# A change to a kernel

A Trainium2 kernel in raw Bass for eight cores. Each change is traced through the code before it is run; then its result is given, and at the end why.

## The inputs

From the reference program:

~~~python
kernel_name = 'mk_seq_preln_d1_jaxref_1024_809a32'
def setup_inputs(seed: int = 0):
    np.random.seed(seed)
    _w = jnp.asarray
    def _L0_attn_setup():
        import jax, jax.numpy as jnp
        import numpy as np
        B, T, D, H = (2, 2048, 1024, 16)
        Dh = D // H
        def _rope(q, k):
            t = q.shape[2]
            dh = q.shape[3]
            inv_freq = 1.0 / 10000.0 ** (jnp.arange(0, dh, 2, dtype=jnp.float32) / dh)
            pos = jnp.arange(t, dtype=jnp.float32)
            freqs = pos[:, None] * inv_freq[None, :]
            sin = jnp.sin(freqs)[None, None]
            cos = jnp.cos(freqs)[None, None]
            def rot(x):
                xe, xo = (x[..., ::2], x[..., 1::2])
                re = xe * cos - xo * sin
                ro = xe * sin + xo * cos
                return jnp.stack([re, ro], axis=-1).reshape(x.shape)
            return (rot(q), rot(k))
        key = jax.random.key(seed)
        k1, k2, k3 = jax.random.split(key, 3)
        s = 1.0 / np.sqrt(D)
        return {'x': jax.random.normal(k1, (B, T, D), dtype=jnp.float32), 'w_qkv': jax.random.normal(k2, (3 * D, D), dtype=jnp.float32) * s, 'b_qkv': jnp.zeros((3 * D,), dtype=jnp.float32), 'w_out': jax.random.normal(k3, (D, D), dtype=jnp.float32) * s, 'b_out': jnp.zeros((D,), dtype=jnp.float32)}
    _L0_attn_in = _L0_attn_setup()
    def _L0_ffn_setup():
        import jax, jax.numpy as jnp
        import numpy as np
        OUT_FEATURES = 512
        IN_FEATURES = 512
        def _unfold_tt(G1, G2):
            W = jnp.einsum('abcd,cefg->abefdg', G1, G2)
            return W.reshape(OUT_FEATURES, IN_FEATURES)
        key = jax.random.key(seed)
        ks = jax.random.split(key, 5)
        std = np.sqrt(2.0 / IN_FEATURES).astype(np.float32)
        x = jax.random.normal(ks[0], (8, 4096, 2 * IN_FEATURES), dtype=jnp.float32)
        G1_R = jax.random.uniform(ks[1], (1, 32, 4, 32), jnp.float32, -std, std)
        G2_R = jax.random.uniform(ks[2], (4, 16, 1, 16), jnp.float32, -std, std)
        G1_I = jax.random.uniform(ks[3], (1, 32, 4, 32), jnp.float32, -std, std)
        G2_I = jax.random.uniform(ks[4], (4, 16, 1, 16), jnp.float32, -std, std)
        bias_real = jnp.zeros((OUT_FEATURES,), jnp.float32)
        bias_imag = jnp.zeros((OUT_FEATURES,), jnp.float32)
        return {'x': x, 'G1_R': G1_R, 'G2_R': G2_R, 'G1_I': G1_I, 'G2_I': G2_I, 'bias_real': bias_real, 'bias_imag': bias_imag}
    _L0_ffn_in = _L0_ffn_setup()
    _d = {
        "L0_attn_x": _L0_attn_in["x"],
        "L0_attn_w_qkv": _L0_attn_in["w_qkv"],
        "L0_attn_b_qkv": _L0_attn_in["b_qkv"],
        "L0_attn_w_out": _L0_attn_in["w_out"],
        "L0_attn_b_out": _L0_attn_in["b_out"],
        "L0_ffn_G1_R": _L0_ffn_in["G1_R"],
        "L0_ffn_G2_R": _L0_ffn_in["G2_R"],
        "L0_ffn_G1_I": _L0_ffn_in["G1_I"],
        "L0_ffn_G2_I": _L0_ffn_in["G2_I"],
        "L0_ffn_bias_real": _L0_ffn_in["bias_real"],
        "L0_ffn_bias_imag": _L0_ffn_in["bias_imag"],
    }
    _x0 = _d["L0_attn_x"]
    _d["L0_attn_x"] = jax.random.normal(jax.random.fold_in(jax.random.key(seed), 1), (16, 2048, 1024), dtype=_x0.dtype)
    del _x0
    return _d
~~~

## The kernel

This version passes the check below. Parts that the changes do not touch are left out, as marked.

~~~python
import numpy as np
import contextlib
import ml_dtypes
import concourse.bass as bass
import concourse.mybir as mybir
from concourse.bass_utils import run_bass_kernel_spmd
F32 = mybir.dt.float32
BF16 = mybir.dt.bfloat16
AF = mybir.ActivationFunctionType
ALU = mybir.AluOpType
AX = mybir.AxisListType
NCORES = 8
D = 1024
DH = 64
NFREQ = 32
SPW = 512
EPS = 1e-5
MASKED = 30000.0
LAG = 4
NP, NPT, NX, NO, NH, NST = 3, 5, 3, 3, 2, 6
KR = 6
def _qk_perm():
    perm = np.zeros(2 * D, dtype=np.int64)
    r = 0
    for base in (0, D):
        for jb in range(4):
            for eo in (0, 1):
                for hm in range(4):
                    for i in range(NFREQ):
                        perm[r] = base + 64 * (4 * jb + hm) + 2 * i + eo
                        r += 1
    return perm
def _theta_tables(T):
    inv_freq = 1.0 / 10000.0 ** (np.arange(0, DH, 2, dtype=np.float64) / DH)
    pos = np.arange(T, dtype=np.float64)
    th = pos[None, :] * inv_freq[:, None]
    out = []
    for shift in (0.0, np.pi / 2):
        red = np.mod(th + shift + np.pi, 2 * np.pi) - np.pi
        hi = np.clip(red.astype(np.float32), -3.1415925, 3.1415925)
        out.append(np.tile(hi, (4, 1)))
    return out
def _host_consts(T):
    c = {}
    c["ident"] = np.eye(128, dtype=np.float32).astype(ml_dtypes.bfloat16)
    c["posmask"] = (np.triu(np.ones((128, 128), np.float32), k=1) * MASKED
                    ).astype(ml_dtypes.bfloat16)
    th = _theta_tables(T)
    c["th"] = np.stack([t.reshape(128, T // SPW, SPW) for t in th], axis=2
                       ).transpose(1, 0, 2, 3).copy()
    return c
def _beats(NB, TT):
    out = []
    for b in range(NB):
        for g in range(4):
            for tt in range(TT):
                nh = 4 if tt < 4 else 2 if tt < 8 else 1
                for h0 in range(0, 4, nh):
                    out.append((b, g, tt, h0, nh))
    return out
def _slot_parts(beat, i):
    b, g, tt, h0, nh = beat
    nk = 128 * (tt + 1)
    if nh == 4:
        return [(2 * i, 0, nk, 0), (2 * i + 1, 0, nk, SPW)]
    if nh == 2:
        return [(h0 + i, 0, nk, 0)]
    return [(h0, 0, 1024, 0)] if i == 0 else [(h0, 1024, nk - 1024, 0)]
NPRE = NX + NPT
NFIRST = 16
def _x_turn(n):
    return n if n < NX else n - NPT if n >= NPRE else None
def _x_before(n):
    r = _x_turn(n)
    if r is None or r < NX:
        return None
    return r - NX if r < 2 * NX else n - NX
class Plan:
    def __init__(self, NB, TT):
        self.NB, self.TT = NB, TT
        self.beats = beats = _beats(NB, TT)
        self.N = N = len(beats)
        self.first, self.last = {}, {}
        for k, (b, g, tt, h0, nh) in enumerate(beats):
            self.first.setdefault((b, g, tt), k)
            self.last[b, g, tt] = k
        self.EXP, self.JM = [], []
        self.SLOT, self.PREV = [], []
        ne = nj = at = 0
        user = [-1] * 6
        for bt in beats:
            nj += bt[4] == 1
            self.JM.append(nj)
            for i in range(2):
# ... lines 95 to 99 left out
                self.SLOT.append(SPW * at)
                self.PREV.append(max(user[at:at + need]))
                user[at:at + need] = [len(self.SLOT) - 1] * need
                at += need
        self.place()
    def place(self):
        NB, TT, N, beats = self.NB, self.TT, self.N, self.beats
        jobs = []
        where = {}
        def job(key, nominal, deadline, cost, *needs):
            jobs.append((nominal, deadline, cost, key, needs))
        def start(s):
            return self.first[s // 4, s % 4, 0] if s < 4 * NB else N
        def span_jobs(s, sp, nq, nv, dq, dv):
            b, g = s // 4, s % 4
            x = [(("XT", b, t), 1.5) for t in range(4 * sp, 4 * sp + 4)]
            for m in "QK":
                u = 8 * s + 2 * sp + (m == "K")
# ... lines 118 to 128 left out
        for s in range(4 * NB):
            b, g = s // 4, s % 4
            s0, sn = start(s), start(s + 1)
            if s == 0:
                for t in range(4):
                    job(("XT", 0, t), -60, -50, 0.7)
                span_jobs(0, 0, -50, -50, -40, -40)
                for t in range(4, 8):
                    job(("XT", 0, t), -40, -30, 0.7)
                span_jobs(0, 1, -30, -2, -8, 2)
                for t in range(8, 12):
                    job(("XT", 0, t), -6, 2, 0.7)
            span_jobs(s, 2, s0, s0 + LAG + 2, s0 + 7, s0 + 13)
            if s == 0:
                for t in range(12, 16):
                    job(("XT", 0, t), 2, 10, 0.7)
                job(("BO", 0), 24, 40, 1.75)
                job(("BO", 1), 24, 40, 1.75)
# ... lines 147 to 150 left out
            if g == 3 and b + 1 < NB:
                for t in range(TT):
                    last = ("F", 8 * s + 2 * (t // 4) + 1, 1)
                    vlast = ("V", s, t // 4, 1)
                    nom = (s0 - 16, s0 - 10, s0 + 7, s0 + 15)[t // 4] + 1.5 * (t % 4)
                    job(("XT", b + 1, t), nom, nom + 8, 0.7,
                        (last, 0.5), (vlast, 0.5))
            if g == 3:
                for t in range(TT):
                    nom = self.last[b, 3, t] + LAG + 3
                    dl = self.first[b + 1, 0, t] + LAG - 1 if b + 1 < NB else N
                    for h in range(2):
                        job(("OP", b, t, h), nom, dl, 1.95,
                            *([(("OP", b, t, 0), 0)] if h else []))
                    job(("X2", b, t), nom + 2.5, dl + 4, 0.7, (("OP", b, t, 1), 3.0),
                        *([(("FF", b, t - 1, 1), 0.5)] if t else []))
                    for h in range(2):
                        job(("FF", b, t, h), nom + 3.5, dl + 6, 1.95, (("X2", b, t), 1.0),
                            *([(("FF", b, t, 0), 0)] if h else []))
        jobs.sort(key=lambda j: j[0])
        self.fills = []
        self.at = at = {}
        self.pos = pos = where
        self.xorder = []
        self.lorder = []
        free = []
        credit = 0.0
        left = list(jobs)
        def put(k, half, key):
            at.setdefault((k, half), []).append(len(self.fills))
            pos[key] = k + 0.5 * half
            self.fills.append(key)
        def eligible(key, needs, now):
            if any(n not in pos or pos[n] + lag > now for n, lag in needs):
                return False
            if key[0] in ("XT", "OP") and (key[0] == "XT" or key[3] == 0):
                n = len(self.xorder)
                old = _x_before(n)
                if old is not None and (free[old] is None or free[old] + 2.0 > now):
                    return False
            if key[0] in ("XT", "X2") and len(self.lorder) >= NH:
                return pos[self.lorder[-NH]] + 2.0 <= now and pos[self.lorder[-1]] + 0.5 <= now
            return True
        def placed(k, half, key):
            put(k, half, key)
            now = k + 0.5 * half
            if key[0] == "XT":
                self.xorder.append(key)
                free.append(now - 0.5)
            if key[0] == "OP" and key[3] == 0:
                self.xorder.append(key[:3])
                free.append(None)
            if key[0] == "FF" and key[3] == 1:
                free[self.xorder.index(("OP",) + key[1:3])] = now + 2.5
            if key[0] in ("XT", "X2"):
                self.lorder.append(key[:3])
        span = []
        for bt in beats:
            b, g, tt, h0, nh = bt
            cols = 128 * (tt + 1) * nh
            span.append(max(2.3, cols / 960 + 0.3 + 0.9, cols / 1200 + 0.19 * nh + 0.9))
        tick = [0.0]
        for k in range(N + 80):
            tick += [tick[-1] + (span[k] if k < N else 3.0) / 2] * 1
            tick += [tick[-1] + (span[k] if k < N else 3.0) / 2] * 1
        def pace(h):
# ... lines 217 to 219 left out
            rate = total = 0.0
            for d in sorted(todo):
                total += todo[d]
                d2 = int(2 * d)
                if d2 > h + 120:
                    break
                if d2 > h + 1:
                    rate = max(rate, total / (tick[d2] - tick[h]))
                else:
                    rate = 1.0
            return rate
        k = -64
        while left or k < N + LAG + 1:
            for half in range(2):
                now = k + 0.5 * half
                inside = 0 <= k < N
                if inside:
                    h = 2 * k + half
                    credit += 1.04 * pace(h) * (tick[h + 1] - tick[h])
                else:
                    credit += 1.6 if k < 0 else 2.0
                q = k - LAG
                if half == 0 and 0 <= q < N and (beats[q][4] != 1 or beats[q][3] % 2):
                    put(k, 0, ("PV", q))
                credit = min(credit, 2.0 if inside else 2.5)
                here = len(at.get((k, half), []))
                for turn in range(here, 2 if inside else 99):
                    ready = [j for j in left if j[0] <= now and eligible(j[3], j[4], now)]
                    late = sorted((j for j in ready if j[1] <= now), key=lambda j: j[1])
                    soon = sorted(ready, key=lambda j: (j[1], j[0]))
                    if inside and turn > here and not late:
                        break
                    found = late[0] if late else soon[0] if soon and credit > 0 else None
                    if found is None:
                        break
                    left.remove(found)
                    placed(k, half, found[3])
                    credit -= found[2]
            k += 1
            assert k < N + 200, left[:5]
        self.K0 = min(kk for kk, _ in at) - 6
        self.K1 = k + 8
        for b in range(1, NB):
            for t in range(TT):
                assert pos["OP", b - 1, t, 1] < self.first[b, 0, t] + LAG, (b, t)
        for s in range(4 * NB):
            for sp in range(4):
                k0 = self.first[s // 4, s % 4, 4 * sp]
                assert pos["F", 8 * s + 2 * sp + 1, 1] <= k0 - 4.5 or s + sp == 0, (s, sp)
                assert pos["V", s, sp, 1] < k0 + LAG, (s, sp)
        self.num = {key: j for j, key in enumerate(self.fills)}
        self.nth = {}
        count = {}
        kind = {"F": "qe", "V": "ve", "XT": "xt", "X2": "xt", "OP": "x2", "FF": "y",
                "PV": "n", "BO": "bo"}
        for key in self.fills:
            c = kind[key[0]]
            count[c] = count.get(c, 0) + 1
            self.nth[key] = count[c]
        self.pv_of = {}
        for key in self.fills:
            if key[0] == "PV":
                q = key[1]
                self.pv_of[q] = key
                if beats[q][4] == 1:
                    self.pv_of[q - 1] = key
        self.others()
    def others(self):
        self.dve, self.act, self.pool, self.sp = {}, {}, {}, {}
        pool, sp, st, rs, ln = [], [], [], [], []
        done = {}
        for (k, half), ns in sorted(self.at.items()):
            for j in ns:
                key = self.fills[j]
                p = k + 0.5 * half
                if key[0] in ("F", "V", "XT", "X2"):
                    self.act.setdefault((k, half), []).append(key)
                if key[0] == "PV" and self.beats[key[1]][4] == 1:
                    self.act.setdefault((k, half), []).append(key)
                if key[0] in ("OP", "FF", "PV", "BO"):
                    self.dve.setdefault((k, half), []).append(key)
                if key[0] == "XT":
                    n = self.xorder.index(key)
                    st.append((p - 3.5, ("ST",) + key[1:3]))
                    (pool if n >= NFIRST else sp).append((p - 6.5, ("LD", n)))
                if key[0] == "OP" and key[3] == 0:
                    n = self.xorder.index(key[:3])
                    pool.append((p - 2.5, ("LD", n)))
                if key[0] in ("XT", "X2"):
                    rs.append((p - 2.0, ("RS",) + key))
                    ln.append((p - 1.0, ("LN",) + key))
                    if key[0] == "XT":
                        done[self.xorder.index(key)] = p - 0.5
                if key[0] == "FF" and key[3] == 1:
                    pool.append((p + 1.3, ("OUT",) + key[1:3]))
                if key[0] == "F" and key[2] == 1:
                    pool.append((p + 1.0, ("ROPE", key[1])))
                if key[0] == "V" and key[2] == 3 and key[3] == 1 and key[1] + 1 < 4 * self.NB:
                    pool.append((max(p, self.pos["F", 8 * key[1] + 7, 1]) + 1.5,
                                 ("W", key[1] + 1)))
                if key[0] == "PV" and key[1] == self.last[self.beats[key[1]][:3]]:
                    sp.append((p + 1.4, ("ON", key[1])))
        for got, where in ((st, self.dve), (rs + ln, self.act)):
            for p, key in reversed(sorted(got, key=lambda e: e[0])):
                where.setdefault((int(np.floor(p)), int(2 * p) % 2), []).insert(0, key)
        for k in range(self.N):
            sp.append((k + 1.3, ("PT", k)))
        for c in range(8):
            pool.append((6 + 1.5 * c, ("WO", c)))
        pool.append((3, ("FFLD", 0)))
        for i in range(8):
            pool.append((28 + 6 * i, ("UN", i)))
        load = {}
        for p, key in pool + sp:
            if key[0] == "LD":
                load[key[1]] = p
        for p, key in pool:
            if key[0] == "OUT":
                done[self.xorder.index(("OP",) + key[1:])] = p + 1.2
        for n in range(len(self.xorder)):
            load[n] = max(load[n], done.get(_x_before(n), -999) + 0.01,
                          load.get(n - 1, -999) + 0.001)
        pool, sp = ([(load[key[1]] if key[0] == "LD" else p, key) for p, key in order]
                    for order in (pool, sp))
        pool.sort(key=lambda e: e[0])
        sp.sort(key=lambda e: e[0])
        self.pool_order = [key for _, key in pool]
        self.sp_order = [key for _, key in sp]
        lds = [key[1] for key in self.pool_order if key[0] == "LD"]
        assert lds == sorted(lds) and lds[0] == NFIRST
        assert all(key[0] == "XT" for key in self.xorder[:NFIRST])
        lns = [key[1:] for at in sorted(self.act) for key in self.act[at] if key[0] == "LN"]
        assert lns == self.lorder, [(a, b_) for a, b_ in zip(lns, self.lorder) if a != b_][:4]
        roots = [key[1:] for at in sorted(self.act) for key in self.act[at] if key[0] == "RS"]
        assert roots == self.lorder, [(a, b_) for a, b_ in zip(roots, self.lorder) if a != b_][:4]
def build_nc(NB, T):
    TT = T // 128
    NSP = T // SPW
    P = Plan(NB, TT)
    beats, N, EXP, JM = P.beats, P.N, P.EXP, P.JM
    fills, num, nth = P.fills, P.num, P.nth
    NSTEP = 4 * NB
    nc = bass.Bass("TRN2", target_bir_lowering=False,
                   dynamic_dma_scratch_size=16384)
    d_x = nc.dram_tensor("x", [NB, T, D], F32, kind="ExternalInput").ap()
    d_w = nc.dram_tensor("wg", [4, D, 768], F32, kind="ExternalInput").ap()
    d_bcols = nc.dram_tensor("bcols", [128, 16], F32, kind="ExternalInput").ap()
    d_bv = nc.dram_tensor("bvcol", [128, 8], F32, kind="ExternalInput").ap()
    d_woutT = nc.dram_tensor("woutT", [D, D], F32, kind="ExternalInput").ap()
    d_bout = nc.dram_tensor("bout", [1, D], F32, kind="ExternalInput").ap()
    d_gg = nc.dram_tensor("cores", [2, 128, 576], F32, kind="ExternalInput").ap()
    d_fb = nc.dram_tensor("fb", [1, 1024], F32, kind="ExternalInput").ap()
    d_c = {k: nc.dram_tensor(k, list(v.shape),
                             BF16 if v.dtype == ml_dtypes.bfloat16 else F32,
                             kind="ExternalInput").ap()
           for k, v in _host_consts(T).items()}
    d_y = nc.dram_tensor("y", [NB, T, D], F32, kind="ExternalOutput").ap()
    es = contextlib.ExitStack()
    def sem(name):
        return es.enter_context(nc.semaphore(name))
    def sb(name, shape, dt=F32):
        return es.enter_context(nc.sbuf_tensor(name, shape, dt))
    with es:
        ident = sb("identS", [128, 128], BF16)
        posmask = sb("maskS", [128, 128], BF16)
        sel = [sb(f"selS{i}", [128, 128], BF16) for i in range(2)]
        biasT = sb("biasT", [128, D], BF16)
        bcols = sb("bcolsS", [128, 16])
        bvcol = sb("bvcolS", [128, 8], BF16)
        mn = sb("mnS", [128, 32])
        fac = sb("facS", [128, 16])
        part = [sb(f"partS{i}", [128, 130]) for i in range(2)]
        rcp = sb("rcpS", [128, 16])
        eps = sb("epsS", [128, 1])
        lnst = [sb(f"lnS{i}", [128, 16]) for i in range(NST)]
        c4 = sb("c4", [128, T], BF16)
        s4 = sb("s4", [128, T], BF16)
        wo = sb("woS", [128, 8 * D], BF16)
        wt = [sb(f"wtS{i}", [128, 2048], BF16) for i in range(2)]
        xT = sb("xT", [128, 8 * T], BF16)
        oT = sb("oT", [128, 8 * T], BF16)
        qS = sb("qS", [128, 4 * 2 * SPW], BF16)
        kS = sb("kS", [128, KR * 2 * SPW], BF16)
        vS = sb("vS", [128, KR * 16 * 65], BF16)
        wS = sb("wS", [128, 8 * 768], BF16)
        pS = [sb(f"pS{i}", [128, T], BF16) for i in range(NP)]
        ptS = [sb(f"ptS{i}", [128, T], BF16) for i in range(NPT)]
        onS = [sb(f"onS{i}", [128, 256], BF16) for i in range(NO)]
        xr = [sb(f"xr{i}", [128, D]) for i in range(NX)]
        xh = [sb(f"xh{i}", [128, D], BF16) for i in range(NH)]
        def xbuf(n):
            r = _x_turn(n)
            return ptS[n - NX].ap().bitcast(F32) if r is None else xr[r % NX].ap()
        x2T = sb("x2T", [128, D + 512], BF16)
        eo_f = sb("eoF", [128, 2 * SPW])
        eo_t = sb("eoT", [128, 2 * SPW])
        stg = sb("stg", [128, 2 * SPW], BF16)
        oT32 = oT.ap().bitcast(F32)
        th = [oT32[:, 1024 * s:1024 * s + 1024] for s in range(NSP)]
        un_u = oT32[:, 6144:6656]
        un_v = oT32[:, 6656:6720]
        un_p = oT32[:, 6720:7232]
        un_a = oT32[:, 7232:7744]
        bo_f = oT32[0:1, 5120:6144]
        sc = es.enter_context(nc.psum_tensor("sc", [128, 3 * 1024], F32))
        gb = [es.enter_context(nc.psum_tensor(f"gb{i}", [128, SPW], F32)) for i in range(2)]
        s_c, s_b, s_w, s_wo, s_g, s_fl = map(sem, ("s_c", "s_b", "s_w", "s_wo", "s_g", "s_fl"))
        s_th = [sem(f"s_th{s}") for s in range(NSP)]
        s_xl = [sem(f"s_xl{i}") for i in range(NX)]
        s_xp = [sem(f"s_xp{i}") for i in range(NPT)]
        s_x = [sem(f"s_xf{i}") for i in range(NX)]
        s_set, s_trig, s_un, s_wt, s_bo = map(
            sem, ("s_set", "s_trig", "s_un", "s_wt", "s_bo"))
        s_s, s_fill = sem("s_s"), sem("s_fill")
        s_qe, s_ve, s_xt, s_n, s_x2, s_y = map(
            sem, ("s_qe", "s_ve", "s_xt", "s_n", "s_x2", "s_y"))
        s_min, s_m, s_exp, s_fac, s_part, s_sum, s_rc = map(
            sem, ("s_min", "s_m", "s_exp", "s_fac", "s_part", "s_sum", "s_rc"))
        s_pt = [sem(f"s_pt{i}") for i in range(NPT)]
        s_on = [sem(f"s_on{i}") for i in range(NO)]
        s_rm, s_rp, s_rs = map(sem, ("s_rm", "s_rp", "s_rs"))
        s_bn, s_st, s_ln, s_rstd, s_xh = map(sem, ("s_bn", "s_st", "s_ln", "s_rstd", "s_xh"))
        s_out = [sem(f"s_out{i}") for i in range(NX)]
        kinds = {"F": s_qe, "V": s_ve, "XT": s_xt, "X2": s_xt, "OP": s_x2, "FF": s_y,
                 "PV": s_n, "BO": s_bo}
        def released(j):
            return kinds[fills[j][0]], nth[fills[j]]
        def slot(sl):
            return P.SLOT[sl]
        def x_loaded(n):
            r = _x_turn(n)
            if r is None:
                return s_xp[n - NX], 16
            if n < NFIRST:
                return s_x[r % NX], 16 * (r // NX + 1)
            return s_xl[r % NX], 16 * (r // NX - (NFIRST - NPT - 1 - r % NX) // NX)
        def x_load(e, n):
            kind, b, tt = P.xorder[n]
            old = _x_before(n)
            if old is not None:
                okind, ob, ott = P.xorder[old]
                if okind == "XT":
                    e.wait_ge(s_xh, P.lorder.index((okind, ob, ott)) + 1)
                else:
                    e.wait_ge(s_out[_x_turn(old) % NX], store_of[old])
            e.dma_start(out=xbuf(n), in_=d_x[b, 128 * tt:128 * tt + 128, :]
                        ).then_inc(x_loaded(n)[0], 16)
        out_count = {}
        store_of = {}
        for key in P.pool_order:
            if key[0] == "OUT":
                n = P.xorder.index(("OP",) + key[1:])
                r = _x_turn(n) % NX
                out_count[r] = out_count.get(r, 0) + 1
                store_of[n] = 16 * out_count[r]
        def rows(b, g, tt):
            return TT * (4 * b + g) + tt
        def on_landed(e, q):
            for r in range(NO):
                n = len([i for i in range(q + 1) if i % NO == r])
                if n > 0:
                    e.wait_ge(s_on[r], 16 * n)
# ... lines 482 to 488 left out
        def last_fill(s, sp):
            return max([num["F", 8 * s + 2 * sp + 1, 1], num["V", s, sp, 1]])
        block = es.enter_context(nc.Block())
        @block.sync
        def _(e):
# ... lines 494 to 505 left out
            for key in P.sp_order:
# ... lines 507 to 509 left out
                elif key[0] == "PT":
# ... lines 511 to 515 left out
                    e.wait_ge(s_exp, EXP[2 * k + 1])
                    if k >= NPT:
                        e.wait_ge(s_fill, num[P.pv_of[k - NPT]] + 1)
                    e.dma_start_transpose(
                        out=ptS[k % NPT].ap()[:, 0:w].rearrange("p (c q) -> p c q", q=128),
                        in_=pS[k % NP].ap()[:, 0:w]).then_inc(s_pt[k % NPT], 16)
                else:
                    b, g, tt, h0, nh = beats[key[1]]
# ... lines 524 to 533 left out
                    e.dma_start_transpose(
                        out=oT3[:, 2 * g:2 * g + 2, 128 * tt:128 * tt + 128],
                        in_=onS[q % NO].ap()).then_inc(s_on[q % NO], 16)
        @block.tensor
        def _(e):
# ... lines 539 to 566 left out
            def project(j, bank, u, eo):
                s, sp, m = u // 8, u // 2 % 4, u % 2
                if eo == 0:
                    if m == 0 and sp == 0:
                        e.wait_ge(s_w, 128 * (s + 1))
                    e.wait_ge(s_xt, nth["XT", s // 4, 4 * sp + 3])
                c0 = 256 * m + 128 * eo
                for c in range(8):
                    mm = e.matmul(bank[0:128, 0:SPW], w3[:, c, c0:c0 + 128],
                                  xT3[:, c, SPW * sp:SPW * sp + SPW],
                                  start=(c == 0), stop=(c == 7))
                mm.then_inc(s_fill, 1)
            def project_v(j, bank, s, sp, half):
                e.wait_ge(s_w, 128 * (s + 1))
                e.wait_ge(s_xt, nth["XT", s // 4, 4 * sp + 3])
                for t in range(2):
                    tt = 4 * sp + 2 * half + t
                    for c in range(8):
                        mm = e.matmul(bank[0:128, 256 * t:256 * t + 256],
                                      xT3[:, c, 128 * tt:128 * tt + 128],
                                      w3[:, c, 512:768],
                                      start=(c == 0), stop=(c == 7))
                mm.then_inc(s_fill, 1)
            def turn(j, bank, key):
                n = P.lorder.index(key)
                e.wait_ge(s_xh, n + 1)
                if n == 0:
                    e.wait_ge(s_c, 48)
                for c in range(8):
                    mm = e.transpose(bank.ap().bitcast(BF16)[0:128, 128 * c:128 * c + 128],
                                     xh[n % NH].ap()[:, 128 * c:128 * c + 128],
                                     ident.ap())
                mm.then_inc(s_fill, 1)
            def values(j, bank, q):
# ... lines 601 to 605 left out
                e.wait_ge(s_ve, nth["V", s, tt // 4, 1])
                for kq in sorted({kq for kq, _, _ in heads}):
                    e.wait_ge(s_pt[kq % NPT], 16 * (kq // NPT + 1))
                for n, (kq, h, c0) in enumerate(heads):
                    for c in range(tt + 1):
                        two = nh == 1
                        o = 65 * (2 * n + c // 8 if two else n)
                        mm = e.matmul(bank[0:128, o:o + 65],
                                      ptS[kq % NPT].ap()[:, 128 * (c0 + c):128 * (c0 + c) + 128],
                                      v4[:, (4 * s + c // 4) % KR, c % 4, h, :],
                                      start=(c % 8 == 0 if two else c == 0),
                                      stop=(c == tt or two and c == 7))
                mm.then_inc(s_fill, 1)
            def out_proj(j, bank, b, tt, half):
                if half == 0:
                    on_landed(e, rows(b, 3, tt))
                    e.wait_ge(s_bo, 2)
                for c in range(8):
                    e.matmul(bank[0:128, 0:SPW], oT3[:, c, 128 * tt:128 * tt + 128],
                             wo3[:, c, SPW * half:SPW * half + SPW],
                             start=(c == 0), stop=False)
                e.matmul(bank[0:128, 0:SPW], sel[0].ap(),
                         biasT.ap()[:, SPW * half:SPW * half + SPW],
                         start=False, stop=True).then_inc(s_fill, 1)
            def ffn(j, bank, b, tt, half):
                e.wait_ge(s_xt, nth["X2", b, tt])
                e.wait_ge(s_wt, 8)
                ws = (wt[0], wt[1]) if half == 0 else (wt[1], wt[0])
                for c in range(8):
                    x0 = 128 * c + (512 if c >= 4 and half == 0 else 0)
                    e.matmul(bank[0:128, 0:SPW], x2T.ap()[:, x0:x0 + 128],
                             ws[c // 4].ap()[:, SPW * (c % 4):SPW * (c % 4) + SPW],
                             start=(c == 0), stop=False)
                e.matmul(bank[0:128, 0:SPW], sel[1].ap(),
                         biasT.ap()[:, SPW * half:SPW * half + SPW],
                         start=False, stop=True).then_inc(s_fill, 1)
            def out_bias(j, bank, half):
                e.wait_ge(s_wo, 128)
                e.wait_ge(s_b, 32)
                for c in range(8):
                    mm = e.matmul(bank[0:1, 0:SPW], bvcol.ap()[:, c:c + 1],
                                  wo3[:, c, SPW * half:SPW * half + SPW],
                                  start=(c == 0), stop=(c == 7))
                mm.then_inc(s_fill, 1)
            def fill_half(k, half):
                for j in P.at.get((k, half), []):
# ... lines 652 to 657 left out
                    elif key[0] == "V":
                        project_v(j, bank, *key[1:])
                    elif key[0] in ("XT", "X2"):
                        turn(j, bank, key)
                    elif key[0] == "PV":
# ... lines 663 to 675 left out
        def _(e):
# ... lines 677 to 702 left out
                    w = parts[0][2]
                    e.tensor_reduce(m[:, i:i + 1], sc[0:128, slot(sl):slot(sl) + w],
                                    AX.X, ALU.min).then_inc(s_min, 1)
                if nh == 1 and i == 1:
                    e.wait_ge(s_min, sl + 1)
                    e.tensor_reduce(m[:, 2:3], m[:, 0:2], AX.X, ALU.min).then_inc(s_m, 1)
            def divide(key):
                nonlocal nrc, nsum
                b, g, tt, h0, nh = beats[key[1]]
                j, q = num[key], nth[key] - 1
                nh = max(nh, 2)
                first = 0 if nh == 4 else h0 // 2 * 2
                blk = rows(b, g, tt)
                two = beats[key[1]][4] == 1
                o = gb[j % 2][0:128, 0:65 * nh].rearrange("p (h w) -> p h w", h=nh)
                r = rcp.ap()[:, 4 * (q % 4):4 * (q % 4) + nh]
                if two:
                    nsum += 1
                    o = gb[j % 2][0:128, 0:260].rearrange("p (h n w) -> p h n w", h=2, n=2)[
                        :, :, 1, :]
                    e.wait_ge(s_part, 2 * nsum)
                    e.tensor_tensor(o, o, part[nsum % 2].ap().rearrange(
                        "p (h w) -> p h w", h=2), ALU.add).then_inc(s_sum, 1)
                    e.wait_ge(s_sum, nsum)
                else:
                    e.wait_ge(s_fill, j + 1)
                e.reciprocal(r.rearrange("p (h w) -> p h w", w=1), o[:, :, 64:65]
                             ).then_inc(s_rc, 1)
                nrc += 1
                if blk >= NO:
                    e.wait_ge(s_on[blk % NO], 16 * (blk // NO))
                e.wait_ge(s_rc, nrc)
                e.tensor_tensor(
                    onS[blk % NO].ap()[:, 64 * first:64 * (first + nh)].rearrange(
                        "p (h w) -> p h w", h=nh),
                    o[:, :, 0:64],
                    r.rearrange("p (h w) -> p h w", w=1).to_broadcast([128, nh, 64]),
                    ALU.mult).then_inc(s_n, 1)
            def statistics(key):
                nonlocal nbn
                n = P.lorder.index(key)
                xn = P.xorder.index(key if key[0] == "XT" else ("OP",) + key[1:])
                a = lnst[n % NST].ap()
                x = xbuf(xn)
                if key[0] == "XT":
                    e.wait_ge(*x_loaded(xn))
                else:
                    e.wait_ge(s_x2, nth["OP", key[1], key[2], 1])
                if n >= NST:
                    e.wait_ge(s_xh, n - NST + 1)
                for h in range(2):
                    e.bn_stats(a[:, 6 * h:6 * h + 6], x[:, 512 * h:512 * h + 512]
                               ).then_inc(s_bn, 1)
                    nbn += 1
                e.wait_ge(s_bn, nbn)
                e.bn_aggr(a[:, 12:14], a[:, 0:12].rearrange("p (c f) -> p c f", f=6)
                          ).then_inc(s_bn, 1)
                nbn += 1
                e.wait_ge(s_bn, nbn)
                e.tensor_scalar(a[:, 12:13], a[:, 12:13], -1.0, None, ALU.mult
                                ).then_inc(s_st, 1)
            def residual(key):
                j = num[key]
                b, tt, half = key[1:]
                xn = P.xorder.index(key[:3])
                x = xbuf(xn)[:, SPW * half:SPW * half + SPW]
                if half == 0:
                    e.wait_ge(*x_loaded(xn))
                e.wait_ge(s_fill, j + 1)
                e.tensor_tensor(x, x, gb[j % 2][0:128, 0:SPW], ALU.add).then_inc(s_x2, 1)
                if half == 1:
                    statistics(("X2", b, tt))
            def result(key):
                j = num[key]
                b, tt, half = key[1:]
                x = xbuf(P.xorder.index(("OP", b, tt)))[:, SPW * half:SPW * half + SPW]
                e.wait_ge(s_fill, j + 1)
                e.tensor_tensor(x, x, gb[j % 2][0:128, 0:SPW], ALU.add).then_inc(s_y, 1)
            def bias_row(key):
                j, half = num[key], key[1]
                e.wait_ge(s_fill, j + 1)
                e.wait_ge(s_g, 16)
                e.wait_ge(s_set, 7)
                e.tensor_tensor(biasT.ap()[0:1, SPW * half:SPW * half + SPW],
                                gb[j % 2][0:1, 0:SPW],
                                bo_f[:, SPW * half:SPW * half + SPW], ALU.add
                                ).then_inc(s_bo, 1)
            def between(k, half):
                for key in P.dve.get((k, half), []):
                    if key[0] == "PV":
                        divide(key)
                    elif key[0] == "ST":
                        statistics(("XT",) + key[1:])
                    elif key[0] == "OP":
                        residual(key)
                    elif key[0] == "FF":
                        result(key)
                    else:
                        bias_row(key)
            for k in range(P.K0, P.K1):
                for half in range(2):
                    if 0 <= k < N:
                        minimum(k, half)
                    between(k, half)
        @block.scalar
        def _(e):
            npart = 0
            def trig(s):
                e.wait_ge(s_th[s], 16)
                e.activation(out=s4.ap()[:, SPW * s:SPW * s + SPW], in_=th[s][:, 0:512],
                             func=AF.Sin).then_inc(s_trig, 1)
                e.activation(out=c4.ap()[:, SPW * s:SPW * s + SPW], in_=th[s][:, 512:1024],
                             func=AF.Sin).then_inc(s_trig, 1)
            def exponentials(k, i):
                b, g, tt, h0, nh = beats[k]
                sl = 2 * k + i
                m = mn.ap()[:, 8 * (k % 4):8 * (k % 4) + 8]
                if i == 0 and k >= NP:
                    e.wait_ge(s_pt[(k - NP) % NPT], 16 * ((k - NP) // NPT + 1))
                if nh == 1 and i == 1:
                    e.wait_ge(s_m, JM[k])
                else:
                    e.wait_ge(s_min, sl + 1)
                for h, k0, w, col in _slot_parts(beats[k], i):
                    at = k0 + (h - h0) * 128 * (tt + 1)
                    mc = 2 * i if nh == 1 else h - h0
                    e.activation(out=pS[k % NP].ap()[:, at:at + w],
                                 in_=sc[0:128, slot(sl) + col:slot(sl) + col + w],
                                 func=AF.Exp, scale=-1.0, bias=m[:, mc:mc + 1]
                                 ).then_inc(s_exp, 1)
                if nh == 1 and i == 1:
                    f = fac.ap()[:, k % 16:k % 16 + 1]
                    e.activation(out=f, in_=m[:, 0:1], func=AF.Exp, scale=-1.0,
                                 bias=m[:, 2:3]).then_inc(s_fac, 1)
            def rescale(key):
                nonlocal npart
                j, q = num[key], key[1]
                e.wait_ge(s_fac, JM[q])
                e.wait_ge(s_fill, j + 1)
                if npart >= 2:
                    e.wait_ge(s_sum, npart - 1)
                for n in range(2):
                    kq = q - 1 + n
                    e.activation(out=part[(npart + 1) % 2].ap()[:, 65 * n:65 * n + 65],
                                 in_=gb[j % 2][0:128, 130 * n:130 * n + 65], func=AF.Copy,
                                 scale=fac.ap()[:, kq % 16:kq % 16 + 1]).then_inc(s_part, 1)
                npart += 1
            def projected(key):
                j = num[key]
                u, eo = key[1:]
                g, m = u // 8 % 4, u % 2
                if (u, eo) == (2, 0):
                    for s in range(1, NSP):
                        trig(s)
                e.wait_ge(s_fill, j + 1)
                if u == 0 and eo == 0:
                    e.wait_ge(s_set, 7)
                if eo == 0 and u > 0:
                    e.wait_ge(s_rp, u)
                bc = 8 * m + 2 * g + eo
                e.activation(out=eo_f.ap()[:, SPW * eo:SPW * eo + SPW],
                             in_=gb[j % 2][0:128, 0:SPW], func=AF.Identity,
                             bias=bcols.ap()[:, bc:bc + 1],
                             scale=-0.125 if m == 0 else 1.0).then_inc(s_qe, 1)
            def valued(key):
                j = num[key]
                s, sp, half = key[1:]
                e.wait_ge(s_fill, j + 1)
                old = s - 1 if sp >= 2 else s - 2
                if old >= 0:
                    e.wait_ge(s_fill, num["PV", P.last[old // 4, old % 4, TT - 1]] + 1)
                e.activation(out=v4[:, (4 * s + sp) % KR, 2 * half:2 * half + 2, :, 0:64],
                             in_=gb[j % 2][0:128, 0:SPW].rearrange(
                                 "p (t h w) -> p t h w", t=2, h=4),
                             func=AF.Copy).then_inc(s_ve, 1)
            def turned(key):
# ... lines 879 to 882 left out
                e.wait_ge(s_fill, j + 1)
                if kind == "XT":
                    e.activation(out=xT3[:, :, 128 * tt:128 * tt + 128], in_=src,
                                 func=AF.Copy).then_inc(s_xt, 1)
                else:
                    prev = P.lorder[:P.lorder.index(key)]
                    x2 = [p for p in prev if p[0] == "X2"]
                    if x2:
                        e.wait_ge(s_fill, num[("FF",) + x2[-1][1:] + (1,)] + 1)
# ... lines 892 to 896 left out
            def deviation(key):
                n = P.lorder.index(key)
                a = lnst[n % NST].ap()
                e.wait_ge(s_st, n + 1)
                e.activation(out=a[:, 14:15], in_=a[:, 13:14], func=AF.Ln, bias=eps.ap()
                             ).then_inc(s_ln, 1)
                e.wait_ge(s_ln, n + 1)
                e.activation(out=a[:, 14:15], in_=a[:, 14:15], func=AF.Exp, scale=-0.5
                             ).then_inc(s_rstd, 1)
                e.wait_ge(s_rstd, 2 * n + 1)
                e.activation(out=a[:, 15:16], in_=a[:, 12:13], func=AF.Copy,
                             scale=a[:, 14:15]).then_inc(s_rstd, 1)
            def normalise(key):
                n = P.lorder.index(key)
                xn = P.xorder.index(key if key[0] == "XT" else ("OP",) + key[1:])
                a = lnst[n % NST].ap()
                e.wait_ge(s_rstd, 2 * n + 2)
                if n >= NH:
                    e.wait_ge(s_fill, num[P.lorder[n - NH]] + 1)
                e.activation(out=xh[n % NH].ap(), in_=xbuf(xn), func=AF.Identity,
                             scale=a[:, 14:15], bias=a[:, 15:16]).then_inc(s_xh, 1)
            def between(k, half, early):
                for key in P.act.get((k, half), []):
                    if (key[0] in ("RS", "LN", "PV")) != early:
                        continue
# ... lines 922 to 941 left out
        def _(e):
            nrm = nun = 0
            def load_w(s):
                if s > 0:
                    e.wait_ge(s_fill, last_fill(s - 1, 3) + 1)
                for c in range(8):
                    e.dma_start(out=w3[:, c, :], in_=d_w[s % 4, 128 * c:128 * c + 128, :]
                                ).then_inc(s_w, 16)
# ... lines 950 to 1013 left out
            for key in P.pool_order:
# ... lines 1015 to 1032 left out
                else:
                    b, tt = key[1:]
                    n = P.xorder.index(("OP", b, tt))
                    e.wait_ge(s_y, nth["FF", b, tt, 1])
                    e.dma_start(out=d_y[b, 128 * tt:128 * tt + 128, :], in_=xbuf(n)
                                ).then_inc(s_out[_x_turn(n) % NX], 16)
            for r in range(NX):
                e.wait_ge(s_out[r], 16 * out_count[r])
    return nc
def kernel(L0_attn_x, L0_attn_w_qkv, L0_attn_b_qkv, L0_attn_w_out, L0_attn_b_out,
           L0_ffn_G1_R, L0_ffn_G2_R, L0_ffn_G1_I, L0_ffn_G2_I,
           L0_ffn_bias_real, L0_ffn_bias_imag):
    x = np.ascontiguousarray(np.asarray(L0_attn_x, dtype=np.float32))
    B, T, _ = x.shape
    NB = B // NCORES
    perm = _qk_perm()
    wT = np.asarray(L0_attn_w_qkv, np.float32).T
    wqk = wT[:, perm]
    bq = np.asarray(L0_attn_b_qkv, np.float32)
    shared = {
        "wg": np.stack([np.concatenate([wqk[:, 256 * g:256 * g + 256],
                                        wqk[:, D + 256 * g:D + 256 * g + 256],
                                        wT[:, 2 * D + 256 * g:2 * D + 256 * g + 256]], axis=1)
                        for g in range(4)]),
        "bcols": np.ascontiguousarray(bq[perm].reshape(16, 128).T),
        "bvcol": np.ascontiguousarray(bq[2 * D:].reshape(8, 128).T),
        "woutT": np.ascontiguousarray(np.asarray(L0_attn_w_out, np.float32).T),
        "bout": np.asarray(L0_attn_b_out, np.float32).reshape(1, D),
        "fb": np.concatenate([np.asarray(L0_ffn_bias_real, np.float32),
                              np.asarray(L0_ffn_bias_imag, np.float32)]).reshape(1, 1024),
    }
    cores = []
    for g1, g2 in ((L0_ffn_G1_R, L0_ffn_G2_R), (L0_ffn_G1_I, L0_ffn_G2_I)):
        u = np.asarray(g1, np.float32)[0].transpose(1, 2, 0).reshape(4, 4, 8, 32)
        u = np.broadcast_to(u.transpose(2, 0, 1, 3)[:, None], (8, 16, 4, 4, 32))
        v = np.asarray(g2, np.float32)[:, :, 0, :].transpose(2, 0, 1)
        v = np.broadcast_to(v[None], (8, 16, 4, 16))
        cores.append(np.concatenate([u.reshape(128, 512), v.reshape(128, 64)], axis=1))
    shared["cores"] = np.stack(cores)
    for k, v in _host_consts(T).items():
        shared[k] = v
    nc = build_nc(NB, T)
    in_maps = []
    for c in range(NCORES):
        m = dict(shared)
        m["x"] = np.ascontiguousarray(x[NB * c:NB * (c + 1)])
        in_maps.append(m)
    res = run_bass_kernel_spmd(nc, in_maps, core_ids=list(range(NCORES)))
    return np.concatenate([np.asarray(r["y"]) for r in res.results], axis=0)
~~~

## The check

Each version is built for the chip and then run in the instruction-level simulator with its race detector on. The run must end, and the outputs must be finite and agree with the reference within bounds. A version can fail by a data race, a semaphore race, a deadlock, NaN or inf, wrong values, a read of memory that it has not written, or a refusal by the build. The simulator fills memory that was never written with NaN and refuses most reads of bytes that still belong to an earlier tile. The race detector takes semaphore waits and drains, with what follows from them, as order. Queue order serves between TensorE's matmuls and transposes, except in the row-tile case below; on another engine it does not order a compute instruction's write after an earlier compute instruction's read, whatever the distance. It also counts as data races, when nothing orders them, two engines on one PSUM bank and 32-partition quadrant, reads included; two matmuls from different row tiles of one tiling mode into one bank and quadrant; and two Pool instructions in which different Q7 cores both read or both write the same 16 partitions, the cores being counted from each operand's start partition. A wait on an engine's compute instruction covers its earlier compute instructions. Most reads of SBUF or PSUM bytes last written under another tensor's name are refused, padding included.

## Change 1, to the kernel above

~~~diff
--- before.py
+++ after.py
@@ -17,7 +17,7 @@
 EPS = 1e-5
 MASKED = 30000.0
 LAG = 4
-NP, NPT, NX, NO, NH, NST = 3, 5, 3, 3, 2, 6
+NP, NPT, NX, NO, NH, NST = 3, 5, 4, 3, 2, 6
 KR = 6
 def _qk_perm():
     perm = np.zeros(2 * D, dtype=np.int64)
@@ -300,12 +300,12 @@
                     self.dve.setdefault((k, half), []).append(key)
                 if key[0] == "XT":
                     n = self.xorder.index(key)
-                    st.append((p - 3.5, ("ST",) + key[1:3]))
                     (pool if n >= NFIRST else sp).append((p - 6.5, ("LD", n)))
                 if key[0] == "OP" and key[3] == 0:
                     n = self.xorder.index(key[:3])
                     pool.append((p - 2.5, ("LD", n)))
                 if key[0] in ("XT", "X2"):
+                    st.append((p - 2.5, ("ST",) + key))
                     rs.append((p - 2.0, ("RS",) + key))
                     ln.append((p - 1.0, ("LN",) + key))
                     if key[0] == "XT":
@@ -360,7 +360,7 @@
     fills, num, nth = P.fills, P.num, P.nth
     NSTEP = 4 * NB
     nc = bass.Bass("TRN2", target_bir_lowering=False,
-                   dynamic_dma_scratch_size=16384)
+                   dynamic_dma_scratch_size=8192)
     d_x = nc.dram_tensor("x", [NB, T, D], F32, kind="ExternalInput").ap()
     d_w = nc.dram_tensor("wg", [4, D, 768], F32, kind="ExternalInput").ap()
     d_bcols = nc.dram_tensor("bcols", [128, 16], F32, kind="ExternalInput").ap()
@@ -770,8 +770,6 @@
                     e.wait_ge(*x_loaded(xn))
                 e.wait_ge(s_fill, j + 1)
                 e.tensor_tensor(x, x, gb[j % 2][0:128, 0:SPW], ALU.add).then_inc(s_x2, 1)
-                if half == 1:
-                    statistics(("X2", b, tt))
             def result(key):
                 j = num[key]
                 b, tt, half = key[1:]
@@ -792,7 +790,7 @@
                     if key[0] == "PV":
                         divide(key)
                     elif key[0] == "ST":
-                        statistics(("XT",) + key[1:])
+                        statistics(key[1:])
                     elif key[0] == "OP":
                         residual(key)
                     elif key[0] == "FF":
~~~

### Trace

1. Hunks in order.
 - `NX` 3 to 4: a fourth `xr`; one more each of `s_x`, `s_xl`, `s_out`; `NPRE` 8 to 9; the tiles that borrow `ptS` become n=4..8.
 - The `ST` entry moves from XT only at `p - 3.5` to XT and X2 at `p - 2.5`, its key now carrying the kind.
 - `dynamic_dma_scratch_size` 16384 to 8192.
 - `residual` no longer calls `statistics`; `between` on DVE calls `statistics(key[1:])`.

2. Space in bytes per partition. Constants and small tiles through `lnst`: 4836. `c4`,`s4` 8192; `wo` 16384; `wt` 8192; `xT`,`oT` 65536; `qS` 8192; `kS` 12288; `vS` 12480; `wS` 12288; `pS` 12288; `ptS` 20480; `onS` 1536; `xr` 16384; `xh` 4096; `x2T` 3072; `eo_f`,`eo_t` 8192; `stg` 2048. The total is 216484. The Trainium skill gives 224 KiB active per partition less the descriptor scratch: 229376 - 8192 = 221184, leaving about 4700. Before, it was 212388 against about 212800. The new buffer fits only because of the smaller scratch. PSUM is unchanged.

3. Is 8 KiB of scratch enough? Visible Pool DMAs are 128-row transfers: `d_w` rows of 768, `d_x` and `d_y` rows of 1024, all with contiguous rows. The Trainium skill puts such a transfer at about nine descriptors per side per engine. The set-up DMAs at lines 950 to 1013 are left out. Nothing printed overflows; some doubt about the builder's accounting remains.

4. Buffer turns. n=0..3 use `xr[0..3]`; n=4..8 give `ptS[n - NX]` = 0..4; n=9 gives r=4 on `xr[0]`. `_x_before(9)` = 4-4 = 0; `_x_before(12)` = 3; n=13 has r=8, so 13-4 = 9, whose r=4. Each names the previous user of the same `xr`.

5. Load counts. SP loads r=0..10. n=16 has r=11, residue 3: `r // NX - (10 - 3) // NX` = 2-1 = 1, so 16 on `s_xl[3]`, its first. n=17 has r=12, residue 0: 3-2 = 1. n=20 has r=15, residue 3: 3-1 = 2. A later load on one semaphore follows its predecessor's consumption through `s_xh` or `s_out`, so increments cannot mix. `s_out` and `store_of` both use `_x_turn(n) % NX`, and the final wait runs over four residues.

6. Could PT overwrite an x tile in `ptS[4]`? It now holds XT tile 8, nominal -6 and deadline 2; previously the last was tile 7. Its LN is one beat before its turn, while PT 4 is ordered at 5.3. The guard before `dma_start_transpose` lies in left-out lines 511 to 515, so its index is unseen; the plan's timing leaves room for such a wait.

7. Does the ST order match the counts? `deviation` waits `s_st, n + 1`, n from `lorder`. All ST now share one offset, so a stable sort by p reproduces placement order, and the reversed `insert(0, ...)` keeps it. From the third entry, `pos[self.lorder[-1]] + 0.5 <= now` removes ties. First, middle and last entries therefore increment in `lorder` order.

8. Removed call: can X2 statistics precede its residual? X2 needs `(("OP", b, t, 1), 3.0)`, so ST sits at least 0.5 after that residual in DVE order. The data wait stays: `e.wait_ge(s_x2, nth["OP", key[1], key[2], 1])`. Later `result` writes are behind `s_st`, `s_xh`, `s_xt`, then `s_fill`; no unordered overwrite appears.

9. `lnst` reuse: ST n waits `s_xh` n-5, the normalise of n-6. With `NH` spacing p_n >= p_{n-6} + 6, that LN at p_{n-6}-1 precedes ST at p_n-2.5.

10. Deadlock? RS on ACT at p-2.0 waits for ST at p-2.5, placed at the front of its DVE slot, right after that slot's `minimum`. ST's load can wait on LN of the old tile at p_old-1 or on OUT at FF+1.3. With old XT four loads back, p_n is about p_old+4 or more. With old OP, `free` forces p_n >= FF+4.5, so ST is at FF+2.0 or later, after the `result` at FF that lets OUT go. XT's offset shrinking by one beat widens this margin. No cycle closes on printed lines.

11. Plan assertions: a fourth buffer loosens `eligible` but can alter the greedy placement; the `F`, `V` and `OP` deadlines cannot be evaluated by hand. The order assertions hold, since RS and LN keep their fixed offsets.

12. Weighing: the riskiest new access is the X2 read of `xbuf` at its own slot, closed by the `s_x2` wait and the 3.0 lag. Remaining risks are the scratch size, a plan assertion and the unseen PT guard. The forecast is a pass.

Verdict before the run: it passes the check (chance of passing: 82 in 100).

### Result

The version passed the check. It also gave the right result on a Trainium2 chip.

## Why change 1 passed

A near version failed with a data race:

~~~text
RaceCondition: Single-core race (core 0)
WRITE(lnS1) without proper synchronization with prior op READ(lnS1) which is Activation instruction #810, but this WRITE is only synchronized with Activation instructions through #806.
Prior Instruction I-19635 : ACT Activation out=[dt.float32@lnS1_set+15:[[16, 128], [1, 1]]] in=[dt.float32@lnS1_set+12:[[16, 128], [1, 1]], 0, dt.float32@lnS1_set+14:[[16, 128], [1, 1]], 0] func=ActivationFunctionType.Copy  update:S[s_rstd]++1
Current Instruction I-15486 : DVE BNStatsAggregate out=[dt.float32@lnS1_set+12:[[16, 128], [1, 2]]] in=[dt.float32@lnS1_set:[[16, 128], [1, 12]]]  update:S[s_bn]++1
~~~

From that version to this one:

~~~diff
--- before.py
+++ after.py
@@ -301,5 +301,4 @@
                 if key[0] == "XT":
                     n = self.xorder.index(key)
-                    st.append((p - 3.5, ("ST",) + key[1:3]))
                     (pool if n >= NFIRST else sp).append((p - 6.5, ("LD", n)))
                 if key[0] == "OP" and key[3] == 0:
@@ -307,4 +306,5 @@
                     pool.append((p - 2.5, ("LD", n)))
                 if key[0] in ("XT", "X2"):
+                    st.append((p - 2.5, ("ST",) + key))
                     rs.append((p - 2.0, ("RS",) + key))
                     ln.append((p - 1.0, ("LN",) + key))
@@ -320,4 +320,7 @@
                 if key[0] == "PV" and key[1] == self.last[self.beats[key[1]][:3]]:
                     sp.append((p + 1.4, ("ON", key[1])))
+        for got, where in ((st, self.dve), (rs + ln, self.act)):
+            for p, key in reversed(sorted(got, key=lambda e: e[0])):
+                where.setdefault((int(np.floor(p)), int(2 * p) % 2), []).insert(0, key)
         for k in range(self.N):
             sp.append((k + 1.3, ("PT", k)))
@@ -337,8 +340,4 @@
             load[n] = max(load[n], done.get(_x_before(n), -999) + 0.01,
                           load.get(n - 1, -999) + 0.001)
-        st = [(max(p, load[self.xorder.index(("XT",) + key[1:])] + 1.0), key) for p, key in st]
-        for got, where in ((st, self.dve), (rs + ln, self.act)):
-            for p, key in reversed(sorted(got, key=lambda e: e[0])):
-                where.setdefault((int(np.floor(p)), int(2 * p) % 2), []).insert(0, key)
         pool, sp = ([(load[key[1]] if key[0] == "LD" else p, key) for p, key in order]
                     for order in (pool, sp))
@@ -772,6 +771,4 @@
                 e.wait_ge(s_fill, j + 1)
                 e.tensor_tensor(x, x, gb[j % 2][0:128, 0:SPW], ALU.add).then_inc(s_x2, 1)
-                if half == 1:
-                    statistics(("X2", b, tt))
             def result(key):
                 j = num[key]
@@ -794,5 +791,5 @@
                         divide(key)
                     elif key[0] == "ST":
-                        statistics(("XT",) + key[1:])
+                        statistics(key[1:])
                     elif key[0] == "OP":
                         residual(key)
~~~

The easiest place to break was the order of the statistics. `deviation` waits only for a count, `e.wait_ge(s_st, n + 1)`, with n from `lorder`, so DVE must run the statistics in `lorder` order. The printed assertions check `LN` and `RS` but not `ST`.

This version queues both kinds with `st.append((p - 2.5, ("ST",) + key))`. One common offset, a stable sort and reversed front insertion preserve the order in which turns were placed.

The near version held XT statistics back to `load[...] + 1.0` where that was later than p, and ran X2 statistics inside `residual`. A later tile could then supply the count for a delayed earlier one, and ACT could read that tile's slot before `bn_aggr` wrote it.

The message fits. The Copy reading columns 12 and 14 of `lnS1` is `deviation`'s last instruction, and the racing write is `bn_aggr`. The write cannot be a later tile's, because `e.wait_ge(s_xh, n - NST + 1)` covers the reader six tiles earlier. With increments in `lorder` order, the reader's own write or an earlier tile's would have come before the read, so the order was broken; the message does not name the tile. The deciding rule is the code's: a count does not say which tile supplied it.

The kernel before the change also mixed two placements. Only its particular schedule kept the order there; no printed assertion did. The passing simulator run and the correct chip result are separate evidence.

The trace in hindsight. The forecast was right. Step 7 decided it: a shared offset keeps `s_st` increments in `lorder` order. Step 12 instead ranked the X2 read as riskiest; that access was also closed.

Step 10, "p_n is about p_old+4 or more", is false as a bound: `free.append(now - 0.5)` with `free[old] + 2.0 > now` guarantees only p_old+1.5, since OP loads between are not spaced by `lorder`. That puts ST at p_old-1.0 or later, the old tile's LN slot.

The byte total 216484, the slack of about 4700 and the load counts recount correctly. Steps 3 and 6 rested on left-out lines and step 11 on an uncomputed placement. The result settles these for this build: the scratch sufficed, the plan assertions held, and no race arose on `ptS[4]`.

To carry over. When an instruction waits on a shared count indexed by one order, check that every producer increments in that order, especially when a change delays one kind of producer or issues another kind from a different place.
